# A change to a kernel

A Trainium2 kernel in Tile for eight cores. Each change is traced through the code before it is run; then its result is given, and at the end why.

## The inputs

From the reference program:

~~~python
kernel_name = 'mk_early_fusion_d1_tok_img1024_r4_10bf60'
~~~

The reference program's inputs, by name, type and shape, before any split over the cores:

~~~text
x: bfloat16 [32, 256, 64, 2]
txt: bfloat16 [32, 77, 256]
L0_tok_log_dt: bfloat16 [256]
L0_tok_inv_A_real: bfloat16 [256, 64]
L0_tok_A_imag: bfloat16 [256, 64]
L0_tok_B_ri: bfloat16 [256, 64, 2]
L0_attn_w_attn: bfloat16 [256, 768]
L0_attn_b_attn: bfloat16 [768]
L0_attn_w_proj: bfloat16 [256, 256]
L0_attn_b_proj: bfloat16 [256]
L0_ffn_ln_g: bfloat16 [256]
L0_ffn_ln_b: bfloat16 [256]
L0_ffn_bn_g: bfloat16 [256]
L0_ffn_bn_b: bfloat16 [256]
L0_ffn_bn_mean: bfloat16 [256]
L0_ffn_bn_var: bfloat16 [256]
L0_ffn_Wr: bfloat16 [256, 8]
L0_ffn_br: bfloat16 [8]
L0_ffn_W_down: bfloat16 [8, 256, 64]
L0_ffn_b_down: bfloat16 [8, 64]
L0_ffn_W_up: bfloat16 [8, 64, 256]
L0_ffn_b_up: bfloat16 [8, 256]
~~~

## The kernel

This version passes the check below.

~~~python
from contextlib import ExitStack
import concourse.bass as bass
from concourse import mybir
from concourse.libnrt import PhysicalAddress
from concourse.replica_groups import get_dma_mask_from_physical, logical_to_physical_core_id
ALU = mybir.AluOpType
AF = mybir.ActivationFunctionType
F32 = mybir.dt.float32
BF = mybir.dt.bfloat16
U32 = mybir.dt.uint32
I32 = mybir.dt.int32
ET = mybir.EngineType
PSUM = bass.MemoryType.PSUM
MESH = ("core_a", "core_b", "hbm")
GROUPS = [list(range(8))]
S = 333
SP = 384
NB = 4
CH = [(0, 128), (128, 128), (256, 77)]
PW = 666
LS = 2.0**-28
DMAX = 4e27
RMAX = 4e26
POFF = [0, 333, 538]
EPS = 1e-5
def input_shard_spec():
    return {
        "x": (None, MESH, None, None),
        "txt": (MESH, None, None),
        "L0_tok_log_dt": (MESH,),
        "L0_tok_inv_A_real": (MESH, None),
        "L0_tok_A_imag": (MESH, None),
        "L0_tok_B_ri": (MESH, None, None),
    }
def kernel(tc, ins, outs):
    nc = tc.nc
    V, G, A, T = nc.vector, nc.gpsimd, nc.scalar, nc.tensor
    out = outs[0]
    st = ExitStack()
    cp = st.enter_context(tc.tile_pool(name="const", bufs=1))
    wk = st.enter_context(tc.tile_pool(name="work", bufs=2))
    def ct(name, shape, dt=BF):
        return cp.tile(shape, dt, name=name)
    mm = T.matmul
    A.preload_act_table_set("natural_log_exp_and_others")
    eps1 = ct("eps1", [128, 1], F32)
    V.memset(eps1[:], EPS)
    eps2 = ct("eps2", [128, 1], F32)
    V.memset(eps2[:], EPS * EPS)
    P0 = ct("P0", [32, 257])
    xn = ct("xn", [128, 8, 128])
    xv = ins["x"][:, :, :, :].rearrange("c h n r -> (c h) (n r)").rearrange("(t p) f -> p t f", p=128)
    nc.sync.dma_start(out=P0[:, 0:64], in_=ins["L0_tok_inv_A_real"][:, :])
    nc.scalar.dma_start(out=P0[:, 256:257], in_=ins["L0_tok_log_dt"][:].unsqueeze(1))
    nc.sync.dma_start(out=P0[:, 64:128], in_=ins["L0_tok_A_imag"][:, :])
    nc.scalar.dma_start(out=P0[:, 128:256], in_=ins["L0_tok_B_ri"][:, :, :].rearrange("h n r -> h (n r)"))
    nc.sync.dma_start(out=xn[:, 0:4, :], in_=xv[:, 0:4, :])
    nc.scalar.dma_start(out=xn[:, 4:8, :], in_=xv[:, 4:8, :])
    wa = ct("wa", [128, 2, 768])
    nc.sync.dma_start(out=wa[:], in_=ins["L0_attn_w_attn"][:, :].rearrange("(k p) c -> p k c", p=128))
    txn = ct("txn", [77, NB, 256])
    nc.sync.dma_start(out=txn[:], in_=ins["txt"][:, :, :].rearrange("c s d -> s c d"))
    wp = ct("wp", [128, 2, 256])
    nc.sync.dma_start(out=wp[:], in_=ins["L0_attn_w_proj"][:, :].rearrange("(k p) c -> p k c", p=128))
    wd = ct("wd", [128, 2, 8, 64])
    for k in range(2):
        nc.sync.dma_start(out=wd[:, k], in_=ins["L0_ffn_W_down"][:, k * 128 : (k + 1) * 128, :].rearrange("e p h -> p e h"))
    wu = ct("wu", [65, 8, 256])
    nc.sync.dma_start(out=wu[0:64], in_=ins["L0_ffn_W_up"][:, :, :].rearrange("e h d -> h e d"))
    idf = ct("idf", [128, 128], F32)
    G.memset(idf[:], 1.0)
    G.affine_select(idf[:], idf[:], pattern=[[1, 128]], compare_op=ALU.is_equal, fill=0.0, base=0, channel_multiplier=-1)
    idb = ct("idb", [128, 128])
    G.tensor_copy(idb[:], idf[:])
    vecs = ["L0_attn_b_proj", "L0_ffn_ln_g", "L0_ffn_ln_b", "L0_ffn_bn_g", "L0_ffn_bn_b", "L0_ffn_bn_mean", "L0_ffn_bn_var"]
    vrow = ct("vrow", [20, 128])
    for i, n in enumerate(vecs):
        nc.gpsimd.dma_start(out=vrow[2 * i : 2 * i + 2, :], in_=ins[n][:].rearrange("(k p) -> k p", p=128))
    nc.gpsimd.dma_start(out=vrow[14:20, :], in_=ins["L0_attn_b_attn"][:].rearrange("(k p) -> k p", p=128))
    bdr = ct("bdr", [8, 64])
    nc.gpsimd.dma_start(out=bdr[:], in_=ins["L0_ffn_b_down"][:, :])
    wr = ct("wr", [128, 2, 8])
    nc.gpsimd.dma_start(out=wr[:], in_=ins["L0_ffn_Wr"][:, :].rearrange("(k p) e -> p k e", p=128))
    brb = ct("brb", [128, 8])
    nc.gpsimd.dma_start(out=brb[:], in_=ins["L0_ffn_br"][:].unsqueeze(0).to_broadcast([128, 8]))
    nc.gpsimd.dma_start(out=wu[64:65], in_=ins["L0_ffn_b_up"][:, :].unsqueeze(0))
    o256 = ct("o256", [128, 128])
    G.memset(o256[:], 1.0 / 256)
    cO = ct("cO", [128, 128])
    G.memset(cO[:], -1.0 / 256)
    cI = ct("cI", [128, 128])
    G.tensor_tensor(cI[:], idb[:], cO[:], op=ALU.add)
    o256f = ct("o256f", [128, 128], F32)
    G.memset(o256f[:], 1.0 / 256)
    ones1 = ct("ones1", [128, 1])
    G.memset(ones1[:], 1.0 / 256)
    onesp = ct("onesp", [128, 2, 32])
    G.memset(onesp[:], 0.0)
    G.memset(onesp[:, 0, 0:16], 1.0)
    G.memset(onesp[:, 1, 16:32], 1.0)
    iota8 = ct("iota8", [128, 8], F32)
    G.iota(iota8[:], pattern=[[1, 8]], base=0, channel_multiplier=0, allow_small_or_imprecise_dtypes=True)
    msk = ct("msk", [128, 2], F32)
    mrow = ct("mrow", [128, 8, 16], F32)
    G.memset(mrow[:], 0.0)
    G.memset(mrow[:, 0:8:2, :], 1.0)
    hT = ct("hT", [128, 2, NB, SP])
    G.memset(hT[:, :, :, S:SP], 0.0)
    PT = [ct(f"PT{i}", [128, 2, PW]) for i in range(6)]
    flg = ct("flg", [128, 3, 2 * NB], F32)
    bad = ct("bad", [128, 1], I32)
    xTs, kTs, h2s, hids = [], [], [], []
    for i in range(2):
        xTs.append(ct(f"xT{i}", [128, 2, SP]))
        G.memset(xTs[i][:, :, S:SP], 0.0)
        kTs.append(ct(f"kT{i}", [128, 2, 2, SP]))
        G.memset(kTs[i][:, :, :, S:SP], 0.0)
        h2s.append(ct(f"h2{i}", [128, 2, SP]))
        G.memset(h2s[i][:, :, S:SP], 0.0)
        hids.append(ct(f"hid{i}", [65, SP]))
        G.memset(hids[i][:, S:SP], 0.0)
    send = ct("send", [128, 8, 256])
    recv = ct("recv", [128, 8, 256])
    rgat = [ct(f"rgat{b}", [128, 8, 3, 256]) for b in range(NB)]
    ok = ct("ok", [128, 16], F32)
    G.memset(ok[:], 0.0)
    okall = ct("okall", [128, 8, 16], F32)
    idle = ct("idle", [128, 8, 16], F32)
    was = ct("was", [128, 2, 768])
    vT = ct("vT", [128, 20], F32)
    vTb = ct("vTb", [128, 20])
    bp2 = ct("bp2", [128, 2], F32)
    wds = ct("wds", [128, 2, 8, 65])
    G.memset(wds[:, :, :, 64:65], 0.0)
    gw = ct("gw", [128, 2, 512])
    bd2 = ct("bd2", [65, 8], F32)
    wrf = ct("wrf", [128, 2, 8], F32)
    brf = ct("brf", [128, 8], F32)
    def rsqrt(dst, v, n, tag, bias=None):
        t = wk.tile([128, n], F32, name="ln" + tag)
        if bias is None:
            A.activation(t[:], v, AF.Ln)
        else:
            A.activation(t[:], v, AF.Ln, bias=bias)
        A.activation(dst, t[:], AF.Exp, scale=-0.5)
    with tc.tile_pool(name="psA", bufs=1, space=PSUM) as pa, tc.tile_pool(name="wkA", bufs=1) as wa_pool:
        def at(name, shape, dt=F32):
            return wa_pool.tile(shape, dt, name=name)
        dt_ = at("dt_", [32, 1])
        A.activation(dt_[:], P0[:, 256:257], AF.Exp)
        eA = at("eA", [32, 64])
        A.activation(eA[:], P0[:, 0:64], AF.Exp)
        D = at("D", [32, 4, 64])
        m1 = at("m1", [32, 64])
        b2 = at("b2", [32, 64])
        t0 = at("t0", [32, 64])
        t1 = at("t1", [32, 64])
        V.tensor_scalar(b2[:], P0[:, 64:128], dt_[:], 0.5, op0=ALU.mult, op1=ALU.mult)
        V.tensor_tensor(t1[:], b2[:], b2[:], op=ALU.mult)
        V.tensor_scalar(m1[:], eA[:], dt_[:], 0.5, op0=ALU.mult, op1=ALU.mult)
        V.tensor_scalar(m1[:], m1[:], 1.0, None, op0=ALU.add)
        V.tensor_tensor(t0[:], m1[:], m1[:], op=ALU.mult)
        V.tensor_tensor(t0[:], t0[:], t1[:], op=ALU.add)
        V.reciprocal(t0[:], t0[:])
        V.scalar_tensor_tensor(D[:, 1], b2[:], -2.0, t0[:], op0=ALU.mult, op1=ALU.mult)
        V.tensor_tensor(t1[:], m1[:], t0[:], op=ALU.mult)
        V.tensor_scalar(D[:, 0], t1[:], 2.0, -1.0, op0=ALU.mult, op1=ALU.add)
        V.tensor_copy(D[:, 2:4], P0[:, 128:256].rearrange("p (n r) -> p r n", r=2))
        psD = pa.tile([128, 4, 16], F32, name="psD")
        for k in (2, 3, 0, 1):
            for hh in range(2):
                mm(psD[64 * hh : 64 * hh + 64, k, :], D[:, k, :], idf[0:32, 16 * hh : 16 * hh + 16], start=True, stop=True)
        X = at("X", [128, 3, 17, 16])
        V.memset(X[:, 1, 0, :], 1.0)
        V.memset(X[:, 0, 0, :], 0.0)
        V.memset(X[:, 2, 0, :], 0.0)
        V.tensor_copy(X[:, 1:3, 1, :], psD[:, 0:2, :])
        V.tensor_scalar(X[:, 0, 1, :], psD[:, 1, :], -1.0, None, op0=ALU.mult)
        BB = at("BB", [128, 2, 16])
        V.tensor_scalar(BB[:], psD[:, 2:4, :], 2.0, None, op0=ALU.mult)
        BL = at("BL", [128, 2, 2, 16], BF)
        V.tensor_copy(BL[:, 0], BB[:])
        u0 = at("u0", [128, 2, 16, 16])
        u1 = at("u1", [128, 2, 16, 16])
        def double(Z, base, m):
            a0, a1 = base, base + m
            r = Z[:, 1, a1 - 1, :].unsqueeze(1).unsqueeze(1).to_broadcast([128, 2, m, 16])
            i = Z[:, 2, a1 - 1, :].unsqueeze(1).unsqueeze(1).to_broadcast([128, 2, m, 16])
            V.tensor_tensor(u0[:, :, 0:m, :], Z[:, 1:3, a0:a1, :], r, op=ALU.mult)
            V.tensor_tensor(u1[:, :, 0:m, :], Z[:, 0:2, a0:a1, :], i, op=ALU.mult)
            V.tensor_tensor(Z[:, 1:3, a1 : a1 + m, :], u0[:, :, 0:m, :], u1[:, :, 0:m, :], op=ALU.add)
            V.tensor_scalar(Z[:, 0, a1 : a1 + m, :], Z[:, 2, a1 : a1 + m, :], -1.0, None, op0=ALU.mult)
        for m in (1, 2, 4, 8):
            double(X, 1, m)
        Q = at("Q", [128, 2, 3, 16, 8], BF)
        for g in range(2):
            A.activation(Q[:, g], X[:, :, 0:16, 8 * g : 8 * g + 8], AF.Copy)
        Y = at("Y", [128, 3, 8, 16])
        V.tensor_copy(Y[:, :, 0, :], X[:, :, 16, :])
        for m in (1, 2, 4):
            double(Y, 0, m)
        PB = at("PB", [128, 2, 2, 8, 8], BF)
        for g in range(2):
            V.tensor_copy(PB[:, g], Y[:, 1:3, :, 8 * g : 8 * g + 8])
        VT = [at(f"VT{g}", [128, 2, 8, 128], BF) for g in range(2)]
        tA = [at(f"tA{g}", [128, 7, 32, 8], BF) for g in range(2)]
        tB = [at(f"tB{g}", [128, 7, 32, 8], BF) for g in range(2)]
        def outer(E, g, a0, a1):
            n = a1 - a0
            q12 = Q[:, g, 1:3].rearrange("p r b h -> p (r b) h").unsqueeze(1).to_broadcast([128, n, 32, 8])
            q01 = Q[:, g, 0:2].rearrange("p r b h -> p (r b) h").unsqueeze(1).to_broadcast([128, n, 32, 8])
            pr = PB[:, g, 0, a0 - 1 : a1 - 1, :].unsqueeze(2).to_broadcast([128, n, 32, 8])
            pi = PB[:, g, 1, a0 - 1 : a1 - 1, :].unsqueeze(2).to_broadcast([128, n, 32, 8])
            sl = slice(a0 - 1, a1 - 1)
            E.tensor_tensor(tA[g][:, sl], q12, pr, op=ALU.mult)
            E.tensor_tensor(tB[g][:, sl], q01, pi, op=ALU.mult)
            tv = [t[:, sl].rearrange("p a (r b) h -> p a r (b h)", r=2) for t in (tA[g], tB[g])]
            E.tensor_tensor(VT[g][:, :, a0:a1].rearrange("p r a f -> p a r f"), tv[0], tv[1], op=ALU.add)
        psC = pa.tile([128, 2, 32, 16], F32, name="psC")
        for t in range(8):
            for ri in range(2):
                for hh in range(2):
                    lhs = xn[:, t, :].rearrange("p (n r) -> p r n", r=2)[:, ri, :]
                    rhs = idb[:].rearrange("p (c h) -> p c h", h=32)[:, :, 16 * hh : 16 * hh + 16]
                    mm(psC[64 * hh : 64 * hh + 64, ri, 4 * t : 4 * t + 4, :], lhs, rhs, start=True, stop=True)
        C3 = at("C3", [128, 3, 32, 16], BF)
        A.activation(C3[:, 1:3], psC[:], AF.Copy)
        A.activation(C3[:, 0], psC[:, 1], AF.Copy, scale=-1.0)
        GG = at("GG", [128, 2, 64, 16], BF)
        gA = at("gA", [128, 2, 64, 16], BF)
        gB = at("gB", [128, 2, 64, 16], BF)
        def gmul(E, lt, hs):
            n = hs.stop - hs.start
            br_ = BL[:, lt, 0, hs].unsqueeze(1).to_broadcast([128, 64, n])
            bi_ = BL[:, lt, 1, hs].unsqueeze(1).to_broadcast([128, 64, n])
            E.tensor_tensor(gA[:, lt, :, hs], C3[:, 1:3].rearrange("p r c h -> p (r c) h")[:, :, hs], br_, op=ALU.mult)
            E.tensor_tensor(gB[:, lt, :, hs], C3[:, 0:2].rearrange("p r c h -> p (r c) h")[:, :, hs], bi_, op=ALU.mult)
            E.tensor_tensor(GG[:, lt, :, hs], gA[:, lt, :, hs], gB[:, lt, :, hs], op=ALU.add)
        gmul(G, 0, slice(0, 16))
        w0 = at("w0", [128, 2, 16])
        w1 = at("w1", [128, 2, 16])
        V.tensor_tensor(w0[:], BB[:], Y[:, 1, 7, :].unsqueeze(1).to_broadcast([128, 2, 16]), op=ALU.mult)
        V.tensor_tensor(w1[:], BB[:], Y[:, 2, 7, :].unsqueeze(1).to_broadcast([128, 2, 16]), op=ALU.mult)
        V.tensor_tensor(BL[:, 1, 0], w0[:, 0], w1[:, 1], op=ALU.add)
        V.tensor_tensor(BL[:, 1, 1], w0[:, 1], w1[:, 0], op=ALU.subtract)
        for g in range(2):
            A.activation(VT[g][:, :, 0], Q[:, g, 1:3].rearrange("p r b h -> p r (b h)"), AF.Copy)
        def px(shape, dt=F32):
            return pa.tile(shape, dt, name="px", tag="px")
        psv = px([128, 20])
        mm(psv[:], vrow[:], idb[0:20, 0:20], start=True, stop=True)
        A.activation(vT[:], psv[:], AF.Copy)
        A.activation(vTb[:], psv[:], AF.Copy)
        psm = px([128, 1])
        mm(psm[:], mrow[:].rearrange("p a b -> p (a b)"), o256f[:, 0:1], start=True, stop=True)
        V.tensor_scalar(msk[:, 0:1], psm[:], 2.0, None, op0=ALU.mult)
        V.tensor_scalar(msk[:, 1:2], psm[:], -2.0, 1.0, op0=ALU.mult, op1=ALU.add)
        for k in range(2):
            for n in range(2):
                ps = px([128, 384])
                for kk in range(2):
                    mm(ps[:], (cI if k == kk else cO)[:], wa[:, kk, 384 * n : 384 * n + 384], start=(kk == 0), stop=(kk == 1))
                A.activation(was[:, k, 384 * n : 384 * n + 384], ps[:], AF.Copy)
        psX = px([128, 2, NB, 78], BF)
        for b in range(NB):
            for k in range(2):
                T.transpose(psX[:, k, b, 0:77], txn[:, b, 128 * k : 128 * k + 128], idb[0:77, 0:77])
        A.activation(hT[:, :, :, 256:S], psX[:, :, :, 0:77], AF.Copy)
        for k in range(2):
            A.activation(gw[:, k], wd[:, k].rearrange("p e h -> p (e h)"), AF.Copy, scale=vT[:, 2 + k : 3 + k])
        V1 = [ct(f"V1_{b}", [128, 3, 768]) for b in range(2)]
        for b in range(2):
            A.activation(V1[b][:], vT[:, 0:1].unsqueeze(1).to_broadcast([128, 3, 768]), AF.Copy, scale=0.0)
        outer(V, 0, 1, 8)
        gmul(V, 1, slice(0, 8))
        outer(G, 1, 5, 8)
        outer(V, 1, 1, 5)
        gmul(V, 1, slice(8, 16))
        psK = [[pa.tile([128, 8, 2, 32], F32, name=f"psK{g}{hh}") for hh in range(2)] for g in range(2)]
        for g in range(2):
            for h in range(8):
                for ri in range(2):
                    for hh in range(2):
                        ps = slice(64 * hh, 64 * hh + 64)
                        mm(
                            psK[g][hh][:, h],
                            VT[g][ps, ri].rearrange("p a (b h) -> p h (a b)", h=8)[:, h],
                            GG[ps, :, 32 * ri : 32 * ri + 32, 8 * g + h],
                            start=(ri == 0),
                            stop=(ri == 1),
                        )
            for hh in range(2):
                o = send[:].rearrange("p s f -> p (s f)").rearrange("p (dc l h) -> p dc l h", l=2, h=32)
                o = o[:, :, :, 16 * hh + 8 * g : 16 * hh + 8 * g + 8]
                i = psK[g][hh][:].rearrange("p h l c -> p c l h")
                if hh == 0:
                    A.activation(o, i, AF.Copy)
                else:
                    V.tensor_copy(o, i)
    cc = st.enter_context(tc.collective(replica_groups=GROUPS, shared_outs=[recv[:], okall[:], idle[:]] + [r[:] for r in rgat], sems=3 + 2 * NB))
    inc = cc.remote_dma_broadcast_einops(recv[:], send[:], remote_sem=cc.sems[0], rearrange="R p S f -> S p R f")
    cc.wait_inc(cc.sems[0], inc, acquire=[recv[:]])
    sc = st.enter_context(tc.tile_pool(name="sc", bufs=2, space=PSUM))
    pv = st.enter_context(tc.tile_pool(name="pv", bufs=1, space=PSUM))
    mp = st.enter_context(tc.tile_pool(name="mp", bufs=2, space=PSUM))
    def mtile(shape, dt=F32):
        return mp.tile(shape, dt, name="mt", tag="mt")
    def square(src, tag, eng=V):
        sq = wk.tile([128, 2, SP], BF, name="sq" + tag)
        eng.tensor_tensor(sq[:], src, src, op=ALU.mult)
        return sq
    def stats(pairs, tag, second):
        nb = len(pairs)
        n = 3 * nb
        ps = mtile([128, 2, n])
        for i, (t, q) in enumerate(pairs):
            for j in range(3):
                for w, x in ((0, t), (1, q)):
                    for k in range(2):
                        mm(ps[:, w, 3 * i + j : 3 * i + j + 1], x[:, k, 128 * j : 128 * j + 128], ones1[:], start=(k == 0), stop=(k == 1))
        sm = wk.tile([128, 2, n], F32, name="sm" + tag)
        V.tensor_copy(sm[:], ps[:])
        v = wk.tile([128, n], F32, name="va" + tag)
        V.tensor_tensor(v[:], sm[:, 0], sm[:, 0], op=ALU.mult)
        V.tensor_tensor(v[:], sm[:, 1], v[:], op=ALU.subtract)
        rb = wk.tile([128, n], BF, name="rb" + tag)
        if second:
            V.tensor_scalar(v[:], v[:], 0.0, 1.0 + EPS, op0=ALU.max, op1=ALU.mult)
        else:
            V.tensor_scalar(v[:], v[:], 0.0, None, op0=ALU.max)
        return rb, lambda: rsqrt(rb[:], v[:], n, tag, bias=eps2[:] if second else eps1[:])
    def spread(rb, i):
        R = mtile([128, S])
        for j, (s0, w) in enumerate(CH):
            mm(R[:, s0 : s0 + w], rb[:, 3 * i + j : 3 * i + j + 1].to_broadcast([128, 128]), idb[:, 0:w], start=True, stop=True)
        return R
    def unpack(b):
        V.tensor_copy(
            hT[:, :, b, 0:256].rearrange("p l (r h) -> p l r h", h=32),
            recv[:].rearrange("p r (c l h) -> p c l r h", c=NB, l=2)[:, b],
        )
    qTs = {}
    rbs = {}
    prepared = []
    def late_prep():
        for k in range(2):
            ps = mtile([128, 512])
            for kk in range(2):
                mm(ps[:], (cI if k == kk else cO)[:], gw[:, kk], start=(kk == 0), stop=(kk == 1))
            A.activation(wds[:, k, :, 0:64], ps[:].rearrange("p (e h) -> p e h", h=64), AF.Copy)
        yield 2
        psb = mtile([128, 2])
        for m in range(2):
            for k in range(2):
                mm(psb[:, m : m + 1], wp[:, k, 128 * m : 128 * m + 128], vTb[:, 18 + k : 19 + k], start=(k == 0), stop=(k == 1))
        V.tensor_tensor(bp2[:], psb[:], vT[:, 0:2], op=ALU.add)
        yield 2
        psbd = mtile([64, 8])
        mm(psbd[:], bdr[:], idb[0:8, 0:8], start=True, stop=False, skip_group_check=True)
        for e in range(8):
            for k in range(2):
                mm(psbd[:, e : e + 1], wd[:, k, e, :], vTb[:, 4 + k : 5 + k], start=False, stop=(e == 7 and k == 1), skip_group_check=True)
        V.memset(bd2[64:65, :], 1.0)
        V.tensor_copy(bd2[0:64, :], psbd[:])
        yield 2
        bns = wk.tile([128, 2], F32, name="bns")
        V.tensor_scalar(bns[:], vT[:, 12:14], EPS, None, op0=ALU.add)
        rsqrt(bns[:], bns[:], 2, "bn")
        V.tensor_tensor(bns[:], bns[:], vT[:, 6:8], op=ALU.mult)
        yield 2
        cv = wk.tile([128, 2], F32, name="cv")
        V.tensor_tensor(cv[:], vT[:, 4:6], vT[:, 10:12], op=ALU.subtract)
        V.tensor_tensor(cv[:], cv[:], bns[:], op=ALU.mult)
        V.tensor_tensor(cv[:], cv[:], vT[:, 8:10], op=ALU.add)
        yield 2
        gbn = wk.tile([128, 2], F32, name="gbn")
        V.tensor_tensor(gbn[:], bns[:], vT[:, 2:4], op=ALU.mult)
        wr32 = wk.tile([128, 2, 8], F32, name="wr32")
        V.tensor_copy(wr32[:], wr[:])
        gwr = wk.tile([128, 2, 8], F32, name="gwr")
        for k in range(2):
            V.tensor_scalar(gwr[:, k], wr32[:, k], gbn[:, k : k + 1], None, op0=ALU.mult)
        yield 2
        psr = mtile([128, 16])
        for k in range(2):
            mm(psr[:, 0:8], o256f[:], gwr[:, k], start=(k == 0), stop=(k == 1))
        for k in range(2):
            V.tensor_tensor(wrf[:, k], gwr[:, k], psr[:, 0:8], op=ALU.subtract)
        V.tensor_scalar(wrf[:], wrf[:], 1.0 / S, None, op0=ALU.mult)
        yield 2
        psr2 = mtile([128, 8])
        for k in range(2):
            mm(psr2[:], cv[:, k : k + 1].to_broadcast([128, 128]), wr32[:, k], start=(k == 0), stop=(k == 1))
        V.tensor_tensor(brf[:], psr2[:], brb[:], op=ALU.add)
        yield 2
        prepared.append(True)
    def stats_rest():
        sqs = []
        for b in range(1, NB):
            sqs.append((hT[:, :, b, :], square(hT[:, :, b, :], str(b), G)[:]))
            yield 1
        yield 2
        rb, root = stats(sqs, "r", False)
        root()
        yield 4
        for b in range(1, NB):
            rbs[b] = (rb, b - 1)
    def pre(b):
        h = hT[:, :, b, :]
        xT, kT, v1 = xTs[b % 2], kTs[b % 2], V1[b % 2]
        R = spread(*rbs[b])
        V.tensor_tensor(xT[:, :, 0:S], h[:, :, 0:S], R[:].unsqueeze(1).to_broadcast([128, 2, S]), op=ALU.mult)
        qT = wk.tile([128, 2, S], BF, name="qT")
        kf = wk.tile([128, 2, S], BF, name="kf")
        qTs[b] = qT
        yield 3
        for m in (0, 2, 1, 3):
            ps = mtile([128, S])
            for k in range(2):
                mm(ps[:], was[:, k, 128 * m : 128 * m + 128], xT[:, k, 0:S], start=(k == 0), stop=(k == 1))
            bias = vT[:, 14 + m : 15 + m]
            if m < 2:
                V.tensor_scalar(qT[:, m], ps[:], bias, None, op0=ALU.add)
            else:
                V.tensor_scalar(kf[:, m - 2], ps[:], bias, None, op0=ALU.add)
                for par in range(2):
                    V.tensor_scalar(kT[:, m - 2, par, 0:S], kf[:, m - 2], msk[:, par : par + 1], None, op0=ALU.mult)
            yield 1
        for j in range(3):
            ps = mtile([128, 256])
            for k in range(2):
                mm(ps[:], xT[:, k, 128 * j : 128 * j + 128], was[:, k, 512:768], start=(k == 0), stop=(k == 1))
            V.tensor_copy(
                v1[:, j].rearrange("p (g t c) -> p g t c", t=2, c=48)[:, :, :, 0:16],
                ps[:].rearrange("p (g t d) -> p g t d", t=2, d=16),
            )
            yield 1
    def pt(b, u):
        return PT[(8 * b + u) % 6]
    def operands(b, u):
        half = u // 4
        qT, kT = qTs[b], kTs[b % 2]
        hp = (0, 4, 1, 5)[u % 4]
        ops = []
        for hd in (hp, hp + 2):
            rs = slice(32 * (hd // 2), 32 * (hd // 2) + 32)
            ops.append((kT[rs, half, hd % 2, :], qT[rs, half, :], (32 * (hd // 2), 0)))
        return ops
    sss = {}
    def scores(t):
        b, u, part = t // 16, t % 16 // 2, t % 2
        ops = operands(b, u)
        ss = sss[t] = sc.tile([128, 2, 512], F32, name="ss", tag="sc")
        if part == 0:
            for i, (kk, qq, tp) in enumerate(ops):
                mm(ss[:, i, 0:S], kk[:, 0:128], qq, start=True, stop=True, tile_position=tp)
            return
        for i, (kk, qq, tp) in enumerate(ops):
            mm(ss[:, i, 0:205], kk[:, 128:256], qq[:, 128:S], start=True, stop=True, tile_position=tp)
        for i, (kk, qq, tp) in enumerate(ops):
            mm(ss[:, i, 205:282], kk[:, 256:384], qq[:, 256:S], start=True, stop=True, tile_position=tp)
    def exps(t):
        b, u, part = t // 16, t % 16 // 2, t % 2
        P, ss = pt(b, u), sss.pop(t)
        if part == 0:
            A.activation(P[:, :, 0:S], ss[:, :, 0:S], AF.Exp, scale=0.25)
            return
        A.activation(P[:, :, S : S + 282], ss[:, :, 0:282], AF.Exp, scale=0.25)
        blk = P[:].rearrange("p i (c w) -> p i c w", c=2)[:, :, :, 0:128]
        G.affine_select(blk, blk, pattern=[[0, 2], [0, 2], [1, 128]], compare_op=ALU.is_ge, fill=0.0, base=0, channel_multiplier=-1)
        blk = P[0:77, :, 538:615]
        G.affine_select(blk, blk, pattern=[[0, 2], [1, 77]], compare_op=ALU.is_ge, fill=0.0, base=0, channel_multiplier=-1)
    pvs = {}
    order = [0]
    aTs = {}
    def weigh(b, half, par, chunks):
        v1 = V1[b % 2]
        for c in chunks:
            s0, w = CH[c]
            for nd in "ND":
                for g in range(4):
                    P = pt(b, 4 * half + 2 * par + g // 2)[0:w, g % 2, POFF[c] : POFF[c] + S - s0]
                    o = 96 * (4 * half + g) + 32 * par
                    mm(
                        pvs[nd][32 * g : 32 * g + 32, s0:S],
                        v1[0:w, c, o : o + 32] if nd == "N" else onesp[0:w, par],
                        P,
                        start=(par == 0 and c == 0),
                        stop=(par == 1 and c == 2),
                        tile_position=(0, 32 * g),
                        skip_group_check=True,
                    )
    def close(b, half, par):
        yield 3
        i = 2 * b + half
        while order[0] < 2 * i + par:
            yield -1
        if par == 0:
            pvs["N"] = pv.tile([128, S], F32, name="pvN")
            pvs["D"] = pv.tile([128, S], F32, name="pvD")
        weigh(b, half, par, (0, 1, 2))
        if par == 0:
            order[0] += 1
            return
        if half == 0:
            aTs[b] = wk.tile([128, 2, S], BF, name="aT")
        ln_ = wk.tile([128, S], F32, name="lnD")
        V.tensor_scalar(ln_[:], pvs["D"][:], DMAX, None, op0=ALU.min, op1=ALU.max, accum_out=flg[:, 0, i : i + 1])
        yield 4
        A.activation(ln_[:], ln_[:], AF.Ln, scale=LS)
        rec = wk.tile([128, S], F32, name="rec")
        A.activation(rec[:], ln_[:], AF.Exp, scale=-1.0, accum_out=flg[:, 1, i : i + 1])
        yield 2
        V.scalar_tensor_tensor(
            aTs[b][:, half], pvs["N"][:], LS, rec[:], op0=ALU.mult, op1=ALU.mult, accum_out=flg[:, 2, i : i + 1]
        )
        order[0] += 1
        if half == 1:
            add(finish(b), 1 if b == NB - 1 else 2)
            if b == NB - 1:
                add(share_flags(), 2)
    def share_flags():
        yield 3
        good = wk.tile([128, 3, 2 * NB], F32, name="good")
        V.tensor_tensor(good[:, 2], flg[:, 2], flg[:, 2], op=ALU.mult)
        V.tensor_scalar(good[:, 0], flg[:, 0], 0.9 * DMAX, None, op0=ALU.is_lt)
        V.tensor_scalar(good[:, 1], flg[:, 1], RMAX, None, op0=ALU.is_lt)
        V.tensor_scalar(good[:, 2], good[:, 2], 1e37, None, op0=ALU.is_lt)
        gsum = wk.tile([128, 1], F32, name="gsum")
        V.tensor_reduce(gsum[:], good[:], axis=mybir.AxisListType.XY, op=ALU.add)
        yield 3
        ps = mtile([128, 1])
        mm(ps[:], o256f[:], gsum[:], start=True, stop=True)
        V.tensor_copy(ok[:, 0:1], ps[:])
        inc = cc.remote_dma_broadcast_einops(okall[:], ok[:], remote_sem=cc.sems[1 + 2 * NB], repeat="R p f -> S p R f")
        cc.wait_inc(cc.sems[1 + 2 * NB], inc, acquire=[okall[:]])
        yield 8
        tot = wk.tile([128, 1], F32, name="tot")
        V.tensor_reduce(tot[:], okall[:].rearrange("p r f -> p (r f)"), axis=mybir.AxisListType.X, op=ALU.add)
        V.tensor_scalar(bad[:], tot[:], 8.0 * 6 * NB * 128 / 256 - 0.25, None, op0=ALU.is_lt)
    def attend(b):
        qT, kT, v1 = qTs[b], kTs[b % 2], V1[b % 2]
        aT = aTs[b] = wk.tile([128, 2, S], BF, name="aT")
        for half in range(2):
            pn = pv.tile([128, S], F32, name="pvN")
            for hd in range(8):
                g, par = hd // 2, hd % 2
                rs = slice(32 * g, 32 * g + 32)
                for j, (s0, w) in enumerate(CH):
                    ps = mtile([128, S])
                    mm(ps[0:w, :], qT[rs, half, s0 : s0 + w], kT[rs, half, par, 0:S], start=True, stop=True, tile_position=(32 * g, 0))
                    sx = wk.tile([128, S], F32, name="lnD")
                    V.tensor_copy(sx[0:w], ps[0:w])
                    G.affine_select(sx[0:w], sx[0:w], pattern=[[-1, S]], compare_op=ALU.is_ge, fill=-40000.0, base=s0, channel_multiplier=1)
                    mx = wk.tile([128, 1], F32, name="nm")
                    V.tensor_reduce(mx[0:w], sx[0:w], axis=mybir.AxisListType.X, op=ALU.max)
                    V.tensor_scalar(mx[0:w], mx[0:w], -0.25, None, op0=ALU.mult)
                    den = wk.tile([128, 1], F32, name="gs")
                    pr = wk.tile([128, S], F32, name="rec")
                    A.activation(pr[0:w], sx[0:w], AF.Exp, scale=0.25, bias=mx[0:w], accum_out=den[0:w])
                    V.reciprocal(den[0:w], den[0:w])
                    pb = wk.tile([128, 2, S], BF, name="kf")
                    V.tensor_scalar(pb[0:w, 0], pr[0:w], den[0:w], None, op0=ALU.mult)
                    for c, (t0_, kw) in enumerate(CH):
                        pt_ = mtile([128, 128], BF)
                        T.transpose(pt_[0:kw, 0:w], pb[0:w, 0, t0_ : t0_ + kw], idb[0:w, 0:w])
                        V.tensor_copy(PT[c][0:kw, 0, s0 : s0 + w], pt_[0:kw, 0:w])
                for c, (_, kw) in enumerate(CH):
                    o = 96 * (4 * half + g) + 32 * par
                    mm(
                        pn[32 * g : 32 * g + 32, :],
                        v1[0:kw, c, o : o + 32],
                        PT[c][0:kw, 0, 0:S],
                        start=(par == 0 and c == 0),
                        stop=(par == 1 and c == 2),
                        tile_position=(0, 32 * g),
                        skip_group_check=True,
                    )
            V.tensor_copy(aT[:, half], pn[:])
    def finish(b):
        yield 3
        while not prepared:
            yield -1
        yield from ffn(b, rgat)
        yield 2
        gather(b, rgat, 1)
    def ffn(b, bufs):
        h, h2, hid, aT = hT[:, :, b, :], h2s[b % 2], hids[b % 2], aTs[b]
        for m in range(2):
            ps = mtile([128, S])
            for k in range(2):
                mm(ps[:], wp[:, k, 128 * m : 128 * m + 128], aT[:, k, :], start=(k == 0), stop=(k == 1))
            V.scalar_tensor_tensor(h2[:, m, 0:S], ps[:], bp2[:, m : m + 1], h[:, m, 0:S], op0=ALU.add, op1=ALU.add)
            yield 1
        sq = square(h2[:], "2")
        yield 2
        rb, root = stats([(h2[:], sq[:])], "2", True)
        yield 4
        root()
        yield 3
        R2 = spread(rb, 0)
        hr = wk.tile([128, 2, S], BF, name="hr")
        xs = wk.tile([128, 2], F32, name="xs")
        for k in range(2):
            V.scalar_tensor_tensor(hr[:, k], h2[:, k, 0:S], 1.0, R2[:], op0=ALU.mult, op1=ALU.mult, accum_out=xs[:, k : k + 1])
        yield 3
        psl = mtile([128, 8])
        for k in range(2):
            mm(psl[:], xs[:, k : k + 1].to_broadcast([128, 128]), wrf[:, k], start=(k == 0), stop=(k == 1))
        lg = wk.tile([128, 8], F32, name="lg")
        V.tensor_tensor(lg[:], psl[:], brf[:], op=ALU.add)
        mx = wk.tile([128, 8], F32, name="mx")
        ix = wk.tile([128, 8], U32, name="ix")
        V.max(mx[:], lg[:])
        V.max_index(ix[:], mx[:], lg[:])
        nm = wk.tile([128, 1], F32, name="nm")
        V.tensor_scalar(nm[:], mx[:, 0:1], -1.0, None, op0=ALU.mult)
        ixf = wk.tile([128, 1], F32, name="ixf")
        V.tensor_copy(ixf[:], ix[:, 0:1])
        yield 4
        ex = wk.tile([128, 8], F32, name="ex")
        gs = wk.tile([128, 1], F32, name="gs")
        A.activation(ex[:], lg[:], AF.Exp, bias=nm[:], accum_out=gs[:])
        yield 1
        gate = wk.tile([128, 1], F32, name="gate")
        V.reciprocal(gate[:], gs[:])
        oh = wk.tile([65, 8], F32, name="oh")
        V.tensor_scalar(oh[:], iota8[0:65, :], ixf[0:65, :], gate[0:65, :], op0=ALU.is_equal, op1=ALU.mult)
        gb = wk.tile([65, 1], F32, name="gb")
        ohx = wk.tile([65, 8], F32, name="ohx")
        V.scalar_tensor_tensor(ohx[:], oh[:], 1.0, bd2[:], op0=ALU.mult, op1=ALU.mult, accum_out=gb[:])
        e_ = nc.values_load(ix[0:1, 0:1], engines=[ET.PE], min_val=0, max_val=7)
        psh = mtile([65, S])
        wdf = wds[:].rearrange("p k e h -> p k (e h)")
        for k in range(2):
            mm(psh[:], wdf[:, k, bass.ds(e_ * 65, 65)], hr[:, k, :], start=(k == 0), stop=(k == 1))
        yield 1
        A.activation(hid[:, 0:S], psh[:], AF.Relu, bias=gb[:], scale=gate[0:65, :])
        yield 2
        wuf = wu[:].rearrange("p e d -> p (e d)")
        for j in range(3):
            pso = mtile([128, 256])
            js = slice(128 * j, 128 * j + 128)
            for k in range(2):
                mm(pso[:, 128 * k : 128 * k + 128], h2[:, k, js], idb[:], start=(k == 0), stop=False, skip_group_check=True)
            mm(pso[:], hid[:, js], wuf[:, bass.ds(e_ * 256, 256)], start=False, stop=True, skip_group_check=True)
            V.tensor_copy(bufs[b][:, 0, j], pso[:])
            yield 1
    def gather(b, bufs, first):
        sem = cc.sems[first + b]
        g = bufs[b]
        for arm in tc.SwitchCoreId([ET.Pool, ET.SP]):
            rank = arm.logical % 8
            base = arm.logical - rank
            tgt = logical_to_physical_core_id(base, arm.node_id_4)
            tp = PhysicalAddress.from_phys(tgt, node_id=arm.node_id_4)
            if rank != 0:
                mask = get_dma_mask_from_physical(arm.pa.phys, tgt)
                cc.remote_dma(
                    g[:, rank].rearrange("p j d -> p (j d)"),
                    g[:, 0].rearrange("p j d -> p (j d)"),
                    remote_sem=sem,
                    pid=tp.pnc,
                    routing_id=tp.rid,
                    dma_engine_mask=mask,
                )
            else:
                tot = 0
                for r in range(1, 8):
                    src = logical_to_physical_core_id(base + r, arm.node_id_4)
                    tot += bin(get_dma_mask_from_physical(src, tgt)).count("1")
                cc.wait_inc(sem, tot, acquire=[g[:, 1:8]])
                ov = out[:, :, :].rearrange("(r c) s d -> c s r d", c=NB)[b]
                for j, (s0, w) in enumerate(CH):
                    nc.sync.dma_start(out=ov[s0 : s0 + w], in_=g[0:w, :, j, :])
    for b in range(NB):
        unpack(b)
    slot = 0
    fill = []
    def add(g, prio=0):
        fill.append([slot + next(g), g, prio])
    def step(g):
        d = next(g[1], None)
        if d is None:
            fill.remove(g)
        else:
            g[0] = slot + abs(d)
        return d is None or d > 0
    def advance(limit=99):
        for g in sorted(fill, key=lambda g: g[2]):
            if g[0] <= slot and limit:
                limit -= step(g)
    def pre_next(b):
        while b not in rbs:
            yield -1
        yield from pre(b)
    nxt = [None] * (NB + 1)
    with tc.manual_schedule(engines={ET.PE}):
        warm = pv.tile([128, 512], F32, name="pvN")
        def busy(n):
            for _ in range(n):
                mm(warm[:], o256[:], wa[:, 0, 0:512], start=True, stop=True)
        busy(8)
        rb0, root = stats([(hT[:, :, 0, :], square(hT[:, :, 0, :], "0")[:])], "0", False)
        root()
        rbs[0] = (rb0, 0)
        nxt[0] = [0, pre(0), -1]
        fill.append(nxt[0])
        busy(4)
        for n in (2, 1, 0):
            step(nxt[0])
            busy(n)
        scores(0)
        scores(1)
        exps(0)
        exps(1)
        for _ in stats_rest():
            pass
        add(late_prep(), 3)
        for v in range(8 * NB):
            b, u = v // 8, v % 8
            if u == 7 and b + 1 < NB:
                while nxt[b + 1] in fill:
                    slot += 1
                    advance()
            if v:
                exps(2 * v)
                exps(2 * v + 1)
            if v + 1 < 8 * NB:
                scores(2 * v + 2)
                scores(2 * v + 3)
            if u % 2 == 1:
                add(close(b, u // 4, (u % 4) // 2))
            if u == (1 if b else 0) and b + 1 < NB:
                nxt[b + 1] = [slot, pre_next(b + 1), 1]
                fill.append(nxt[b + 1])
            advance(2)
            slot += 1
            advance(2)
            slot += 1
        while fill:
            advance()
            slot += 1
    redo = nc.values_load(bad[0:1, 0:1], min_val=0, max_val=1)
    with tc.If(redo != 0):
        for b in range(NB):
            for j in range(3):
                V.memset(rgat[b][0:1, 1, j, 0:1], 0.0)
                V.tensor_copy(ok[0:1, 1 + 3 * b + j : 2 + 3 * b + j], rgat[b][0:1, 1, j, 0:1])
        inc = cc.remote_dma_broadcast_einops(idle[:], ok[:], remote_sem=cc.sems[2 + 2 * NB], repeat="R p f -> S p R f")
        cc.wait_inc(cc.sems[2 + 2 * NB], inc, acquire=[idle[:]])
        zero = wk.tile([1, 1], F32, name="zero")
        V.tensor_scalar(zero[:], idle[0:1, 7, 1:2], 0.0, None, op0=ALU.mult)
        f0, root = stats([(hT[:, :, 0, :], square(hT[:, :, 0, :], "0")[:])], "0", False)
        root()
        f1, root = stats([(hT[:, :, b, :], square(hT[:, :, b, :], str(b))[:]) for b in range(1, NB)], "r", False)
        root()
        for b in range(NB):
            rbs[b] = (f1, b - 1) if b else (f0, 0)
            for _ in pre(b):
                pass
            attend(b)
            for _ in ffn(b, rgat):
                pass
            V.tensor_tensor(rgat[b][0:1, 0, 0, 0:1], rgat[b][0:1, 0, 0, 0:1], zero[:], op=ALU.add)
            gather(b, rgat, 1 + NB)
    st.close()
~~~

## The check

Each version is built for the chip and then run in the instruction-level simulator with its race detector on. The run must end, and the outputs must be finite and agree with the reference within bounds. A version can fail by a data race, a semaphore race, a deadlock, NaN or inf, wrong values, a read of memory that it has not written, or a refusal by the build. The simulator fills memory that was never written with NaN and refuses most reads of bytes that still belong to an earlier tile. Tile gives a tile its slot at its first write; tiles of one tag take their slots in the order in which the code first writes them, while other ready work may be reordered; a deadlock over slots is found when the kernel is built.

## Change 1, to the kernel above

~~~diff
--- before.py
+++ after.py
@@ -459,6 +459,9 @@
             mm(ss[:, i, 0:205], kk[:, 128:256], qq[:, 128:S], start=True, stop=True, tile_position=tp)
         for i, (kk, qq, tp) in enumerate(ops):
             mm(ss[:, i, 205:282], kk[:, 256:384], qq[:, 256:S], start=True, stop=True, tile_position=tp)
+    def stir(n):
+        for _ in range(n):
+            mm(pvs["D"][:, 336:512], o256[:], was[:, 0, 0:176], start=False, stop=False, skip_group_check=True)
     def exps(t):
         b, u, part = t // 16, t % 16 // 2, t % 2
         P, ss = pt(b, u), sss.pop(t)
@@ -497,7 +500,7 @@
             yield -1
         if par == 0:
             pvs["N"] = pv.tile([128, S], F32, name="pvN")
-            pvs["D"] = pv.tile([128, S], F32, name="pvD")
+            pvs["D"] = pv.tile([128, 512], F32, name="pvD")
         weigh(b, half, par, (0, 1, 2))
         if par == 0:
             order[0] += 1
@@ -505,7 +508,7 @@
         if half == 0:
             aTs[b] = wk.tile([128, 2, S], BF, name="aT")
         ln_ = wk.tile([128, S], F32, name="lnD")
-        V.tensor_scalar(ln_[:], pvs["D"][:], DMAX, None, op0=ALU.min, op1=ALU.max, accum_out=flg[:, 0, i : i + 1])
+        V.tensor_scalar(ln_[:], pvs["D"][:, 0:S], DMAX, None, op0=ALU.min, op1=ALU.max, accum_out=flg[:, 0, i : i + 1])
         yield 4
         A.activation(ln_[:], ln_[:], AF.Ln, scale=LS)
         rec = wk.tile([128, S], F32, name="rec")
@@ -696,7 +699,7 @@
         yield from pre(b)
     nxt = [None] * (NB + 1)
     with tc.manual_schedule(engines={ET.PE}):
-        warm = pv.tile([128, 512], F32, name="pvN")
+        warm = pvs["D"] = pv.tile([128, 512], F32, name="pvD")
         def busy(n):
             for _ in range(n):
                 mm(warm[:], o256[:], wa[:, 0, 0:512], start=True, stop=True)
@@ -728,6 +731,7 @@
                 exps(2 * v + 1)
             if v + 1 < 8 * NB:
                 scores(2 * v + 2)
+                stir(5 if b == 0 else 4)
                 scores(2 * v + 3)
             if u % 2 == 1:
                 add(close(b, u // 4, (u % 4) // 2))
@@ -738,8 +742,11 @@
             slot += 1
             advance(2)
             slot += 1
+        end = sc.tile([128, 2, 512], F32, name="ss", tag="sc")
         while fill:
             advance()
+            for i in range(1):
+                mm(end[:, i % 2, :], o256[:], wa[:, 0, 0:512], start=True, stop=True)
             slot += 1
     redo = nc.values_load(bad[0:1, 0:1], min_val=0, max_val=1)
     with tc.If(redo != 0):
~~~

### Trace

1. The hunks, in order.
 - `stir(n)` is new: n matmuls into `pvs["D"][:, 336:512]`, stationary `o256`, moving `was[:, 0, 0:176]`, `start=False, stop=False, skip_group_check=True`.
 - `close`: the `pvD` tile grows from `[128, S]` to `[128, 512]` F32.
 - `close`: the `V.tensor_scalar` read is cut to `pvs["D"][:, 0:S]`.
 - The warm tile moves from tag `pvN` to tag `pvD` and is also stored in `pvs["D"]`.
 - Main loop: `stir(5)` or `stir(4)` goes between `scores(2v+2)` and `scores(2v+3)`.
 - Tail: a tile `end` of tag `sc`, and one matmul into `end[:, 0, :]` per trip of `while fill`.

2. Operands of `stir`. `o256` is BF [128,128], memset by `G.memset(o256[:], 1.0 / 256)`. `was` is BF [128,2,768]; both `k` rows and both 384-wide halves are filled by `A.activation(was[:, k, 384 * n : ...])` in the first phase. The moving slice has 176 columns and the output 512 − 336 = 176. Its bytes in the tile are 1344 to 2048, inside one 2 KiB bank. The operands are legal, and they are written before the first stir.

3. PSUM space. After `psA` closes, `sc` holds 2 × 4 KiB = 4 banks, `pv` holds one bank each for `pvN` and `pvD`, and `mp` holds 2. That is 8 of 8. 333 F32 was already padded to a bank, and 512 F32 is exactly 2048 bytes, so nothing grows. `end` has the same shape and tag as `ss`.

4. Does `pvs["D"]` exist at the first stir? `pvs = {}` runs when the kernel function reaches that line, ahead of the `manual_schedule` block, and the warm line then sets the key. At v=0 the order is `scores(2)`, `stir(5)`, `scores(3)`. The stir lands in the warm tile, whose 512 columns were written by `busy(8)` with `start=True`. It adds finite products onto finite data. Closed.

5. The first switch of tile. At v=1, `add(close(0, 0, 0))` runs at slot 2, and its first `yield 3` makes it due at slot 5. The stirs of v=1 and v=2 precede that and still go to the warm tile. When the generator resumes, it creates new N and D tiles and runs `weigh(b, half, par, (0, 1, 2))` with no yield between. No stir can be the first writer of a new D tile. The first write is the `weigh` matmul with `start=(par == 0 and c == 0)`.

6. Slot of tag `pvD`, one buffer. The warm tile's accessors are `busy` and the early stirs, all on the tensor engine and earlier in program order. Its release therefore precedes the first `weigh` write in the fixed order. For later switches the old accessors are `weigh`, the stirs and one vector read, all in code before the new `weigh`. `pvs["D"]` always names the newest tile, so no stir touches an old tile after the switch. No slot cycle appears.

7. Does stir damage the accumulation in columns 0 to 332? The group spans par 0 and par 1, and stirs fall between them. The Trainium skill's PSUM page says that `first_mm` clears the bits of the whole bank on the quadrants written, and that a matmul without it changes only its own columns. Stir has `start=False`, so it clears nothing, and its columns 336 to 511 are disjoint from 0 to 332. The sums of `weigh` survive. A `start=True` there would have lost the par 0 part.

8. The opposite direction: what does `weigh` do to the stir columns? For chunk 0 of par 0, all four `g` use `start=True`, one per quadrant at partitions 32g to 32g+31. Bits of columns 336 to 511 are clear on all 128 partitions. The next stir's first matmul overwrites and later ones add. Old or NaN-filled bytes of the new tile are therefore not summed. Columns 333 to 335 are never written, and no line reads them.

9. Does any reader see the stir columns? The full read `pvs["D"][:]` would have had 512 columns against `ln_` of 333; the hunk changes it to `[:, 0:S]`. That is the only reader of D. `attend` uses only `pvN`, and warm is never read.

10. Bank conflict between a stir and the vector read of D? In `close` the read follows `weigh` directly, then `yield 4`, and later stirs write the same bank. The columns differ, yet the PSUM page warns that disjoint columns of one bank still collide across engines. Both are accesses of one tile, and Tile orders any same-bank pair of two engines within a tensor, so the stir waits for the read. Closed by the bank-level tracking.

11. Can that wait close a cycle? The stir waits for the read of group i; the read waits for `weigh` (earlier on the same queue) and for a `lnD` slot. That slot is freed by the `rec` activation of group i−2, emitted earlier in code. That activation needs no later matmul. `scores(2v+3)` waits behind the stir, but `exps(2v+3)` comes after both in code. Every edge points backward in program order.

12. Tensor-engine neighbours and row tiles. Different row tiles of one tiling mode must not write one bank and quadrant concurrently. `scores` uses row tiles 0, 32, 64, 96 but writes `sc` banks. `weigh` starts at row 0 with column tiles 32g, and stir is a full-array matmul from row 0 into all columns. In the D bank both start at row 0, and PSUM writes land in issue order.

13. Group flags. Stir has `stop=False`; per the PSUM page, `last_mm` has no effect on the data. Both `stir` and `weigh` pass `skip_group_check=True`, and the last matmuls before the vector read are those of `weigh` with `stop=True` at c=2. The `busy` matmuls without that flag all precede the first stir. How the check treats a matmul with `stop=False` left in a released tile is not printed; no later checked matmul uses tag `pvD`.

14. The old warm role in `pvN`. The tag's first tile is now written by `weigh` with `start=True`. Nothing else depended on warm being there. `busy` between steps writes D only.

15. The tail. `scores(62)` and `scores(63)` are emitted at v=30, and `exps(62)`, `exps(63)` at v=31. `end` takes the slot of `scores(62)` once `exps(62)` has read it, which is earlier code. The last `close` was just added at v=31, so `fill` is not empty and `end` is written. Its matmul has `start=True, stop=True`, 512 columns, one bank, finite operands; `i % 2` is always 0, and bank 1 is neither written nor read. No later line asks for tag `sc`.

16. Scheduling of the generators. `slot`, `advance` and the priorities are untouched, so the reuse of `PT[(8 * b + u) % 6]` keeps its code order: overwriting still follows the `weigh` lines as before. Semaphores and remote transfers are not touched.

17. Weighing. No fault was found. The riskiest new access is the stir into the live bank of the softmax denominators. Its values are closed by `start=False` with columns 336:512, and its collision by Tile's same-bank ordering within the one tile. The remaining doubt is how the check regards the `stop=False` matmuls, which `skip_group_check=True` answers on the printed lines. The forecast is that the version passes.

Verdict before the run: it passes the check (chance of passing: 88 in 100).

### Result

The version passed the check.

## Why change 1 passed

A near version produced NaN or inf:

~~~text
concourse.bass_interp.WorkerFailure: Worker process crashed during simulation: 1 (exit code 1), 2 (exit code 1), 3 (exit code 1), 4 (exit code 1), 5 (exit code 1), 6 (exit code 1), 7 (exit code 1), 8 (exit code 1)
Worker 1 raised bass_rust.NonfiniteError: dt.float32@lnD_841_set:[[333, 128], [1, 333]]_acted has 21312 nonfinite elements, 50%
(The other workers' errors are in this exception's `raised`, and on stderr.)
~~~

From that version to this one:

~~~diff
--- before.py
+++ after.py
@@ -462,5 +462,5 @@
     def stir(n):
         for _ in range(n):
-            mm(pvs["D"][:, 336:512], o256[:], was[:, 0, 0:176], start=True, stop=True, skip_group_check=True)
+            mm(pvs["D"][:, 336:512], o256[:], was[:, 0, 0:176], start=False, stop=False, skip_group_check=True)
     def exps(t):
         b, u, part = t // 16, t % 16 // 2, t % 2
~~~

The weak place is `stir` writing into the live denominator bank. Each group closes in two `weigh` calls, par 0 then par 1, with stirs between in every group but the last: for the first group, par 0 falls due at slot 5 and par 1 at slot 9, and the stirs of v=3 and v=4 lie between. Only `start=(par == 0 and c == 0)` clears bits, so par 1 must find par 0's bits still set.

The deciding rule is from the Trainium skill's PSUM page: a `first_mm` matmul clears the bits of the whole 2 KiB bank on the quadrants it writes, whatever columns it addresses. The near version's `start=True` therefore cleared the bits of columns 0 to 332 as well. Par 1's chunk 0 covers all 333 columns and then overwrote. `onesp[0:w, par]` for par 1 has zeros in columns 0 to 15, so rows 0 to 15 of each quadrant became 0, and `AF.Ln` of 0 is not finite. That is 64 of 128 rows by 333 columns, 21312 elements, the message's 50% on `lnD`.

`start=False` clears nothing, and columns 336 to 511 are disjoint. The narrowed read `pvs["D"][:, 0:S]` leaves them out. A chip run is not run.

The trace in hindsight. The forecast was right. Step 7 decided it: `start=False` clears no bits, and it named the loss that `start=True` brings, which the near run shows. Step 8 adds that stirs overwrite first, since `weigh` has cleared the bits of their columns. Step 13 rested on unprinted behaviour of the check for the `stop=False` matmuls; the pass settles that build and simulator accept them here. It also agrees with steps 10 and 11, as far as the build and the simulator check slot cycles and bank conflicts.

To carry over. When filler matmuls are put into a PSUM bank that holds an open accumulation, check their `start` flag as well as their columns: `start=True` on disjoint columns still clears the whole bank's bits on the quadrants it writes.
